# Kernel tail reworked: the third cross layer as split float32r matmuls, with the first top-layer matmuls moved ahead and the dense inputs staged in other buffers

A Trainium2 kernel in raw Bass, reviewed for correctness before it was run.

## The reference

~~~python
import numpy as np
import jax
import jax.numpy as jnp
def _softmax(x, axis=-1):
    return jax.nn.softmax(x, axis=axis)
def _gelu(x):
    return jax.nn.gelu(x, approximate=True)
def _silu(x):
    return jax.nn.silu(x)
def _sigmoid(x):
    return jax.nn.sigmoid(x)
def _layernorm(x, axis=-1, eps=1e-05):
    m = jnp.mean(x, axis=axis, keepdims=True)
    v = jnp.var(x, axis=axis, keepdims=True)
    return (x - m) / jnp.sqrt(v + eps)
def _scatter_add(tgt, idx, src, axis=0):
    return tgt.at[idx].add(src)
def _segment_sum(src, seg, n):
    return jax.ops.segment_sum(src, seg, n)
kernel_name = 'mk_dlrm_tower_d1_rec_r8_13831d'
def setup_inputs(seed: int=0):
    np.random.seed(seed)
    _w = jnp.asarray
    def _rec_inputs():
        import jax
        import jax.numpy as jnp
        _tk = jax.random.key(seed)
        dense_ctx = jax.random.normal(jax.random.fold_in(_tk, 190), (512, 16), jnp.float32)
        ids = jnp.stack([jax.random.randint(jax.random.fold_in(_tk, 200 + f), (512,), 0, v, jnp.int32) for f, v in enumerate([125000, 12500, 12500, 1000, 1250, 1000, 1000, 1250, 125000, 1250, 1000, 1250, 12500, 1000, 1250, 12500, 1250, 1250, 125000, 1250, 125000, 1250, 125000, 12500, 12500, 125000, 1000, 1250, 125000, 1250, 12500, 125000, 1250, 125000, 1250, 125000, 125000, 125000, 1250])], axis=1)
        tbl_0 = 0.05 * jax.random.normal(jax.random.fold_in(_tk, 500 + 0), (125000, 16), jnp.float32)
        tbl_1 = 0.05 * jax.random.normal(jax.random.fold_in(_tk, 500 + 1), (12500, 16), jnp.float32)
        tbl_2 = 0.05 * jax.random.normal(jax.random.fold_in(_tk, 500 + 2), (12500, 16), jnp.float32)
        tbl_3 = 0.05 * jax.random.normal(jax.random.fold_in(_tk, 500 + 3), (1000, 16), jnp.float32)
        tbl_4 = 0.05 * jax.random.normal(jax.random.fold_in(_tk, 500 + 4), (1250, 16), jnp.float32)
        tbl_5 = 0.05 * jax.random.normal(jax.random.fold_in(_tk, 500 + 5), (1000, 16), jnp.float32)
        tbl_6 = 0.05 * jax.random.normal(jax.random.fold_in(_tk, 500 + 6), (1000, 16), jnp.float32)
        tbl_7 = 0.05 * jax.random.normal(jax.random.fold_in(_tk, 500 + 7), (1250, 16), jnp.float32)
        tbl_8 = 0.05 * jax.random.normal(jax.random.fold_in(_tk, 500 + 8), (125000, 16), jnp.float32)
        tbl_9 = 0.05 * jax.random.normal(jax.random.fold_in(_tk, 500 + 9), (1250, 16), jnp.float32)
        tbl_10 = 0.05 * jax.random.normal(jax.random.fold_in(_tk, 500 + 10), (1000, 16), jnp.float32)
        tbl_11 = 0.05 * jax.random.normal(jax.random.fold_in(_tk, 500 + 11), (1250, 16), jnp.float32)
        tbl_12 = 0.05 * jax.random.normal(jax.random.fold_in(_tk, 500 + 12), (12500, 16), jnp.float32)
        tbl_13 = 0.05 * jax.random.normal(jax.random.fold_in(_tk, 500 + 13), (1000, 16), jnp.float32)
        tbl_14 = 0.05 * jax.random.normal(jax.random.fold_in(_tk, 500 + 14), (1250, 16), jnp.float32)
        tbl_15 = 0.05 * jax.random.normal(jax.random.fold_in(_tk, 500 + 15), (12500, 16), jnp.float32)
        tbl_16 = 0.05 * jax.random.normal(jax.random.fold_in(_tk, 500 + 16), (1250, 16), jnp.float32)
        tbl_17 = 0.05 * jax.random.normal(jax.random.fold_in(_tk, 500 + 17), (1250, 16), jnp.float32)
        tbl_18 = 0.05 * jax.random.normal(jax.random.fold_in(_tk, 500 + 18), (125000, 16), jnp.float32)
        tbl_19 = 0.05 * jax.random.normal(jax.random.fold_in(_tk, 500 + 19), (1250, 16), jnp.float32)
        tbl_20 = 0.05 * jax.random.normal(jax.random.fold_in(_tk, 500 + 20), (125000, 16), jnp.float32)
        tbl_21 = 0.05 * jax.random.normal(jax.random.fold_in(_tk, 500 + 21), (1250, 16), jnp.float32)
        tbl_22 = 0.05 * jax.random.normal(jax.random.fold_in(_tk, 500 + 22), (125000, 16), jnp.float32)
        tbl_23 = 0.05 * jax.random.normal(jax.random.fold_in(_tk, 500 + 23), (12500, 16), jnp.float32)
        tbl_24 = 0.05 * jax.random.normal(jax.random.fold_in(_tk, 500 + 24), (12500, 16), jnp.float32)
        tbl_25 = 0.05 * jax.random.normal(jax.random.fold_in(_tk, 500 + 25), (125000, 16), jnp.float32)
        tbl_26 = 0.05 * jax.random.normal(jax.random.fold_in(_tk, 500 + 26), (1000, 16), jnp.float32)
        tbl_27 = 0.05 * jax.random.normal(jax.random.fold_in(_tk, 500 + 27), (1250, 16), jnp.float32)
        tbl_28 = 0.05 * jax.random.normal(jax.random.fold_in(_tk, 500 + 28), (125000, 16), jnp.float32)
        tbl_29 = 0.05 * jax.random.normal(jax.random.fold_in(_tk, 500 + 29), (1250, 16), jnp.float32)
        tbl_30 = 0.05 * jax.random.normal(jax.random.fold_in(_tk, 500 + 30), (12500, 16), jnp.float32)
        tbl_31 = 0.05 * jax.random.normal(jax.random.fold_in(_tk, 500 + 31), (125000, 16), jnp.float32)
        tbl_32 = 0.05 * jax.random.normal(jax.random.fold_in(_tk, 500 + 32), (1250, 16), jnp.float32)
        tbl_33 = 0.05 * jax.random.normal(jax.random.fold_in(_tk, 500 + 33), (125000, 16), jnp.float32)
        tbl_34 = 0.05 * jax.random.normal(jax.random.fold_in(_tk, 500 + 34), (1250, 16), jnp.float32)
        tbl_35 = 0.05 * jax.random.normal(jax.random.fold_in(_tk, 500 + 35), (125000, 16), jnp.float32)
        tbl_36 = 0.05 * jax.random.normal(jax.random.fold_in(_tk, 500 + 36), (125000, 16), jnp.float32)
        tbl_37 = 0.05 * jax.random.normal(jax.random.fold_in(_tk, 500 + 37), (125000, 16), jnp.float32)
        tbl_38 = 0.05 * jax.random.normal(jax.random.fold_in(_tk, 500 + 38), (1250, 16), jnp.float32)
        _rk = jax.random.fold_in(_tk, 7)
        W_top1 = 0.05 * jax.random.normal(jax.random.fold_in(_tk, 801), (400, 512), jnp.float32)
        W_top2 = 0.0441942 * jax.random.normal(jax.random.fold_in(_tk, 802), (512, 256), jnp.float32)
        W_top3 = 0.0625 * jax.random.normal(jax.random.fold_in(_tk, 803), (256, 1), jnp.float32)
        b_top1 = jnp.zeros((512,), jnp.float32)
        b_top2 = jnp.zeros((256,), jnp.float32)
        return (dense_ctx, ids, tbl_0, tbl_1, tbl_2, tbl_3, tbl_4, tbl_5, tbl_6, tbl_7, tbl_8, tbl_9, tbl_10, tbl_11, tbl_12, tbl_13, tbl_14, tbl_15, tbl_16, tbl_17, tbl_18, tbl_19, tbl_20, tbl_21, tbl_22, tbl_23, tbl_24, tbl_25, tbl_26, tbl_27, tbl_28, tbl_29, tbl_30, tbl_31, tbl_32, tbl_33, tbl_34, tbl_35, tbl_36, tbl_37, tbl_38, W_top1, b_top1, W_top2, b_top2, W_top3)
    dense_ctx, ids, tbl_0, tbl_1, tbl_2, tbl_3, tbl_4, tbl_5, tbl_6, tbl_7, tbl_8, tbl_9, tbl_10, tbl_11, tbl_12, tbl_13, tbl_14, tbl_15, tbl_16, tbl_17, tbl_18, tbl_19, tbl_20, tbl_21, tbl_22, tbl_23, tbl_24, tbl_25, tbl_26, tbl_27, tbl_28, tbl_29, tbl_30, tbl_31, tbl_32, tbl_33, tbl_34, tbl_35, tbl_36, tbl_37, tbl_38, W_top1, b_top1, W_top2, b_top2, W_top3 = _rec_inputs()
    def _L0_rec_setup():
        import jax, jax.numpy as jnp
        import numpy as np
        B, F0, D = (256, 39, 16)
        CROSS = [128, 128, 128]
        key = jax.random.key(seed)
        k0, k1, k2, k3 = jax.random.split(key, 4)
        inputs = jax.random.normal(k0, (B, F0, D), dtype=jnp.float32)
        f0 = jax.random.normal(k1, (F0 * F0, CROSS[0]), dtype=jnp.float32) * 0.05
        f1 = jax.random.normal(k2, (CROSS[0] * F0, CROSS[1]), dtype=jnp.float32) * 0.05
        f2 = jax.random.normal(k3, (CROSS[1] * F0, CROSS[2]), dtype=jnp.float32) * 0.05
        return {'inputs': inputs, 'f0': f0, 'f1': f1, 'f2': f2}
    _L0_rec_all = _L0_rec_setup()
    _L0_rec_in = {k: v for k, v in _L0_rec_all.items() if k in ('f0', 'f1', 'f2')}
    del _L0_rec_all
    return {'dense_ctx': dense_ctx, 'ids': ids, 'tbl_0': tbl_0, 'tbl_1': tbl_1, 'tbl_2': tbl_2, 'tbl_3': tbl_3, 'tbl_4': tbl_4, 'tbl_5': tbl_5, 'tbl_6': tbl_6, 'tbl_7': tbl_7, 'tbl_8': tbl_8, 'tbl_9': tbl_9, 'tbl_10': tbl_10, 'tbl_11': tbl_11, 'tbl_12': tbl_12, 'tbl_13': tbl_13, 'tbl_14': tbl_14, 'tbl_15': tbl_15, 'tbl_16': tbl_16, 'tbl_17': tbl_17, 'tbl_18': tbl_18, 'tbl_19': tbl_19, 'tbl_20': tbl_20, 'tbl_21': tbl_21, 'tbl_22': tbl_22, 'tbl_23': tbl_23, 'tbl_24': tbl_24, 'tbl_25': tbl_25, 'tbl_26': tbl_26, 'tbl_27': tbl_27, 'tbl_28': tbl_28, 'tbl_29': tbl_29, 'tbl_30': tbl_30, 'tbl_31': tbl_31, 'tbl_32': tbl_32, 'tbl_33': tbl_33, 'tbl_34': tbl_34, 'tbl_35': tbl_35, 'tbl_36': tbl_36, 'tbl_37': tbl_37, 'tbl_38': tbl_38, 'W_top1': W_top1, 'b_top1': b_top1, 'W_top2': W_top2, 'b_top2': b_top2, 'W_top3': W_top3, 'L0_rec_f0': _L0_rec_in['f0'], 'L0_rec_f1': _L0_rec_in['f1'], 'L0_rec_f2': _L0_rec_in['f2']}
def reference(dense_ctx, ids, tbl_0, tbl_1, tbl_2, tbl_3, tbl_4, tbl_5, tbl_6, tbl_7, tbl_8, tbl_9, tbl_10, tbl_11, tbl_12, tbl_13, tbl_14, tbl_15, tbl_16, tbl_17, tbl_18, tbl_19, tbl_20, tbl_21, tbl_22, tbl_23, tbl_24, tbl_25, tbl_26, tbl_27, tbl_28, tbl_29, tbl_30, tbl_31, tbl_32, tbl_33, tbl_34, tbl_35, tbl_36, tbl_37, tbl_38, W_top1, b_top1, W_top2, b_top2, W_top3, L0_rec_f0, L0_rec_f1, L0_rec_f2):
    import jax
    import jax.numpy as jnp
    def _L0_rec_ref(inputs, f0, f1, f2):
        import jax, jax.numpy as jnp
        import numpy as np
        B, F0, D = (256, 39, 16)
        CROSS = [128, 128, 128]
        filters = [f0, f1, f2]
        x0 = inputs
        xk = inputs
        outs = []
        for W in filters:
            b, f, d = x0.shape
            g = xk.shape[1]
            z = jnp.einsum('bfd,bgd->bfgd', x0, xk).reshape(b, f * g, d)
            cur = jnp.einsum('bpd,pm->bmd', z, W)
            outs.append(cur)
            xk = cur
        result = jnp.concatenate(outs, axis=1)
        return jnp.sum(result, axis=-1)
    e = jnp.stack([tbl_0[ids[:, 0]], tbl_1[ids[:, 1]], tbl_2[ids[:, 2]], tbl_3[ids[:, 3]], tbl_4[ids[:, 4]], tbl_5[ids[:, 5]], tbl_6[ids[:, 6]], tbl_7[ids[:, 7]], tbl_8[ids[:, 8]], tbl_9[ids[:, 9]], tbl_10[ids[:, 10]], tbl_11[ids[:, 11]], tbl_12[ids[:, 12]], tbl_13[ids[:, 13]], tbl_14[ids[:, 14]], tbl_15[ids[:, 15]], tbl_16[ids[:, 16]], tbl_17[ids[:, 17]], tbl_18[ids[:, 18]], tbl_19[ids[:, 19]], tbl_20[ids[:, 20]], tbl_21[ids[:, 21]], tbl_22[ids[:, 22]], tbl_23[ids[:, 23]], tbl_24[ids[:, 24]], tbl_25[ids[:, 25]], tbl_26[ids[:, 26]], tbl_27[ids[:, 27]], tbl_28[ids[:, 28]], tbl_29[ids[:, 29]], tbl_30[ids[:, 30]], tbl_31[ids[:, 31]], tbl_32[ids[:, 32]], tbl_33[ids[:, 33]], tbl_34[ids[:, 34]], tbl_35[ids[:, 35]], tbl_36[ids[:, 36]], tbl_37[ids[:, 37]], tbl_38[ids[:, 38]]], axis=1)
    z = _L0_rec_ref(e, L0_rec_f0, L0_rec_f1, L0_rec_f2)
    z = z.reshape(z.shape[0], -1)
    h = jnp.concatenate([z, dense_ctx], axis=1)
    h = jnp.maximum(h @ W_top1 + b_top1, 0.0)
    h = jnp.maximum(h @ W_top2 + b_top2, 0.0)
    y = h @ W_top3
    return y
_drawn_inputs = setup_inputs
def setup_inputs(seed=0):
    import zlib
    import numpy as np
    out = dict(_drawn_inputs(seed))
    spreads = {'b_top1': (0.0, 0.606), 'b_top2': (0.0, 0.277)}
    factors = {'tbl_0': 4.509,
     'tbl_1': 5.386,
     'tbl_2': 4.883,
     'tbl_3': 4.85,
     'tbl_4': 4.601,
     'tbl_5': 5.189,
     'tbl_6': 4.726,
     'tbl_7': 5.001,
     'tbl_8': 4.654,
     'tbl_9': 4.774,
     'tbl_10': 4.887,
     'tbl_11': 4.596,
     'tbl_12': 4.591,
     'tbl_13': 4.516,
     'tbl_14': 4.54,
     'tbl_15': 4.704,
     'tbl_16': 5.168,
     'tbl_17': 4.831,
     'tbl_18': 5.114,
     'tbl_19': 5.088,
     'tbl_20': 4.816,
     'tbl_21': 4.712,
     'tbl_22': 4.611,
     'tbl_23': 4.922,
     'tbl_24': 4.428,
     'tbl_25': 4.716,
     'tbl_26': 4.528,
     'tbl_27': 5.025,
     'tbl_28': 4.306,
     'tbl_29': 4.847,
     'tbl_30': 5.014,
     'tbl_31': 4.45,
     'tbl_32': 5.172,
     'tbl_33': 4.855,
     'tbl_34': 4.718,
     'tbl_35': 4.548,
     'tbl_36': 4.839,
     'tbl_37': 5.321,
     'tbl_38': 4.76,
     'L0_rec_f1': 5.068,
     'L0_rec_f2': 8.0}
    for name, (base, spread) in spreads.items():
        noise = np.random.default_rng([zlib.crc32(name.encode()), seed]).standard_normal(out[name].shape)
        drawn = base * np.exp(spread * noise) if base else spread * noise
        out[name] = jnp.asarray(drawn.astype(out[name].dtype))
    for name, factor in factors.items():
        out[name] = (out[name] * factor).astype(out[name].dtype)
    return out
~~~

## The kernel before

This version passed the check below.

~~~python
from contextlib import ExitStack
import concourse.bass as bass
from concourse import mybir
F32 = mybir.dt.float32
F32R = mybir.dt.float32r
I32 = mybir.dt.int32
ALU = mybir.AluOpType
ACT = mybir.ActivationFunctionType
AX = mybir.AxisListType
P = 128
F = 39
D = 16
B = 512
M = 128
TB = P // D
NT = B // TB
GT = 4
NG = NT // GT
BT = B // P
SHIFTS = (F + 1) // 2
EXT = F + SHIFTS - 1
JC = 3
KC = JC * F
NC1 = -(-SHIFTS // JC)
KLAST = SHIFTS * F - (NC1 - 1) * KC
BANK = 512
FB = BANK // M
NB = -(-F // FB)
RING = 4
ACT_BANKS = (1, 2, 4, 5, 7, 8)
POOL_SUMS = 4
DVE_BANKS = tuple(b for b in range(NB) if b not in ACT_BANKS)
NA = len(ACT_BANKS)
DVE_ADDS = NA - POOL_SUMS + 1
FG = F + 1
L1_AHEAD = 2
DEPTH = L1_AHEAD * GT + 1
H1, H2 = 512, 256
NDENSE = 16
BATCH = NT // BT
GATHERS = 3
TRANSPOSE_AT = {(0, 3): 0, (0, 8): 1, (1, 3): 2, (1, 8): 3, (2, 3): 4, (2, 8): 5, (3, 3): 6}
LAYER1_AT = {(1, 1): 0, (1, 6): 1, (2, 1): 2, (2, 6): 3, (3, 1): 4, (3, 6): 5, (3, 9): 6}
TRANSPOSE_AT_FIRST = {(0, 8): 0, (1, 1): 1, (1, 6): 2, (2, 1): 3, (2, 6): 4, (3, 1): 5, (3, 4): 6}
LAYER1_AT_FIRST = {(1, 3): 0, (1, 8): 1, (2, 3): 2, (2, 8): 3, (3, 2): 4, (3, 6): 5, (3, 9): 6}
PAIRS_EARLY = (None, 1, 3, 5)
PAIRS_LATE = (0, 2, 4, 6)
GRAM_LAG = 2
GRAM_AFTER = 0
GRAM_COPY = 1
BLOCK_RANK = 3
COPY_CUR1 = 4
CLOSE_AFTER = ((0, 1), (2,), (3, 4), ())
def fields(b):
    return range(b * FB, min(F, (b + 1) * FB))
def chunks_beside(group):
    first = isinstance(group, int) and group == 0
    return (TRANSPOSE_AT_FIRST, LAYER1_AT_FIRST) if first else (TRANSPOSE_AT, LAYER1_AT)
def split_after(tile, bank):
    later = [b for b in DVE_BANKS if b >= bank + 2]
    return (tile, later[0]) if later else (tile + 1, DVE_BANKS[0])
DVE_PER_TILE = sum(len(fields(b)) for b in DVE_BANKS)
def dve_products_through(b):
    return sum(len(fields(x)) for x in DVE_BANKS if x <= b)
def cin_tower(nc, ids, tables, w0a, w0b, f1, f2, dense_t, w_top1, b_top1, w_top2, b_top2, w_top3,
              consts, scratch, y):
    with ExitStack() as ctx:
        def sb(name, shape, dt=F32):
            return ctx.enter_context(nc.sbuf_tensor(name, shape, dt))
        def ps(name, shape):
            return ctx.enter_context(nc.psum_tensor(name, shape, F32))
        def sem(name):
            return ctx.enter_context(nc.semaphore(name))
        idx = sb("idx", [P, BT, F], I32)
        one = sb("one", [P, 1])
        idx_batch = sb("idx_batch", [P, F], I32)
        looked = sb("looked", [P, F, D])
        ext = sb("ext", [P, D, EXT])
        const_sb = sb("const_sb", [P, P + TB])
        identity = const_sb[:, 0:P]
        same_sample = const_sb[:, P:P + TB]
        ws_hi = sb("ws_hi", [KC, NC1 * M], F32R)
        ws_lo = sb("ws_lo", [KC, NC1 * M], F32R)
        w1_hi = sb("w1_hi", [P, F * M], F32R)
        w1_lo = sb("w1_lo", [P, F * M], F32R)
        w2 = sb("w2", [P, F, M])
        wt3 = sb("wt3", [P, H2 // P])
        bt1 = sb("bt1", [P, H1 // P])
        bt2 = sb("bt2", [P, H2 // P])
        e_pairs = sb("e_pairs", [P, GT, EXT])
        e_tile = sb("e_tile", [P, GT, EXT])
        pair_prod = sb("pair_prod", [P, 2, GT, KC])
        z_hi = sb("z_hi", [KC, 2, GT * P], F32R)
        z_lo = sb("z_lo", [KC, 2, GT * P], F32R)
        cur1 = sb("cur1", [P, GT * P])
        cur1_hi = sb("cur1_hi", [P, GT, P], F32R)
        cur1_lo = sb("cur1_lo", [P, GT, P], F32R)
        act_prod = sb("act_prod", [P, NA, BANK])
        act_sum = sb("act_sum", [P, BANK])
        pool_sum = sb("pool_sum", [P, 2, BANK])
        dve_acc = sb("dve_acc", [P, 2, FB, M])
        dve_fold = sb("dve_fold", [P, FB // 2, M])
        cur2 = sb("cur2", [P, 2, M])
        e_block = sb("e_block", [P, 2, FG, TB])
        gram = sb("gram", [P, FG, B])
        w1_raw = gram[:, 0:-(-F * M // B), :].rearrange("p a b -> p (a b)")[:, 0:F * M]
        z1 = sb("z1", [P, B])
        ws_a = gram[0:KC, 34:36, :].rearrange("p a b -> p (a b)")[:, 0:NC1 * M]
        ws_b = gram[0:KC, 32:34, :].rearrange("p a b -> p (a b)")[:, 0:NC1 * M]
        wt1 = sb("wt1", [P, 3, H1])
        wt2 = act_prod[:, H1 // P:H1 // P + 2, :].rearrange("p a (b n) -> p (a b) n", n=H2)
        dense = pool_sum[0:NDENSE, 1, :]
        wt1_dense = cur1[0:NDENSE, :]
        h1 = act_prod[:, 0:H1 // P, :]
        h2 = dve_acc[:, :, :, :].rearrange("p c j m -> p c (j m)")
        z3 = act_sum
        y_sb = pool_sum[0:1, 0, :]
        l2 = [ps(f"l2_{r}", [P, BANK]) for r in range(RING)]
        xp = [ps(f"xp_{r}", [P, BANK]) for r in range(2)]
        l1 = ps("l1", [P, BANK])
        gm = ps("gm", [P, BANK])
        ids_in = sem("ids_in")
        consts_in = sem("consts_in")
        w0_in = sem("w0_in")
        w1_in = sem("w1_in")
        w2_in = sem("w2_in")
        weights_in = sem("weights_in")
        top_in = sem("top_in")
        one_made = sem("one_made")
        idx_copied = sem("idx_copied")
        gathered = sem("gathered")
        ext_main = sem("ext_main")
        ext_made = sem("ext_made")
        scratch_written = sem("scratch_written")
        e_pairs_in = sem("e_pairs_in")
        e_tile_in = [sem(f"e_tile_in_{q}") for q in range(GT)]
        ws_made = sem("ws_made")
        w1_hi_made = sem("w1_hi_made")
        w1_lo_made = sem("w1_lo_made")
        block_ones = sem("block_ones")
        pairs_made = sem("pairs_made")
        transposed = sem("transposed")
        z_copied = sem("z_copied")
        z_split = sem("z_split")
        layer1_chunks = sem("layer1_chunks")
        cur1_copied = sem("cur1_copied")
        z1_made = sem("z1_made")
        hi_made = sem("hi_made")
        lo_made = sem("lo_made")
        layer2_bank = sem("layer2_bank")
        act_products = sem("act_products")
        dve_products = sem("dve_products")
        pool_adds = sem("pool_adds")
        dve_adds = sem("dve_adds")
        dve_folds = sem("dve_folds")
        cur2_made = sem("cur2_made")
        block_made = sem("block_made")
        gram_done = sem("gram_done")
        gram_copied = sem("gram_copied")
        z3_done = sem("z3_done")
        z3_copied = sem("z3_copied")
        top1_done = sem("top1_done")
        h1_made = sem("h1_made")
        top2_done = sem("top2_done")
        h2_made = sem("h2_made")
        top3_done = sem("top3_done")
        y_copied = sem("y_copied")
        y_out = sem("y_out")
        block = ctx.enter_context(nc.Block())
        def wait(eng, s, value):
            if not (isinstance(value, int) and value <= 0):
                eng.wait_ge(s, value)
        def groups(eng, body):
            first, last = 1, NG - 3
            for i in range(first):
                body(i, lambda n: n < NT)
            with eng.Fori(first, last) as i:
                body(i, lambda n: True)
            for i in range(last, NG):
                body(i, lambda n: n < NT)
        def slots_before(group, c):
            return group * NC1 + (c - 1 if c >= 2 else -1 if c == 1 else 0)
        def chunk_shifts(c):
            return min(JC, SHIFTS - c * JC)
        def wait_then(eng, s, value):
            eng.wait_ge(ids_in, 16)
            wait(eng, s, value)
        def batches(eng, body):
            for m in range(BATCH):
                body(m, m, 0)
            with eng.Fori(1, BT - 1) as t:
                for s in range(BATCH):
                    body(t * BATCH + s, s, t)
            for m in range((BT - 1) * BATCH, NT + DEPTH):
                body(m, m % BATCH, BT - 1)
        def make_pairs(eng, product, group, c):
            if c == 0:
                eng.wait_ge(e_pairs_in, 16 * (group + 1))
            wait(eng, transposed, slots_before(group, c))
            kc = chunk_shifts(c)
            e = e_pairs[:, :, :]
            row = list(e.ap[0])
            product(pair_prod[:, c % 2, :, 0:kc * F].rearrange("p t (k f) -> p t k f", f=F),
                    bass.AP(e.tensor, e.offset, [row, [EXT, GT], [0, kc], [1, F]]),
                    bass.AP(e.tensor, e.offset + c * JC, [row, [EXT, GT], [1, kc], [1, F]]),
                    ALU.mult).then_inc(pairs_made, 1)
        scratch_rows = scratch.rearrange("b (d f) -> (b d) f", f=EXT)
        @block.sync
        def _(sp):
            sp.dma_start(idx[:, :, :], ids.rearrange("(t p) f -> p t f", p=P)).then_inc(ids_in, 16)
            sp.dma_start(w1_raw.rearrange("g (f h) -> g f h", h=M),
                         f1.rearrange("(f g) h -> g f h", g=M)).then_inc(w1_in, 16)
            sp.dma_start(w2[:, :, :], f2.rearrange("(f h) m -> h f m", h=M)).then_inc(w2_in, 16)
            def write_batch(t):
                wait_then(sp, ext_made, t + 1)
                sp.dma_start(scratch[bass.ds(t * P, P), :],
                             ext[:, :, :].rearrange("p d f -> p (d f)")).then_inc(scratch_written, 16)
            group_rows = scratch_rows.rearrange("(g t p) f -> g p t f", t=GT, p=P)
            def load_pairs(group):
                sp.dma_start(e_pairs[:, :, :], group_rows[bass.ds(group, 1), :, :, :]
                             .rearrange("a p t f -> (a p) t f")).then_inc(e_pairs_in, 16)
            def load_tile(n, q):
                sp.dma_start(e_tile[:, q, :], scratch_rows[bass.ds(n * P, P), :]).then_inc(e_tile_in[q], 16)
            def loads(m, s, batch):
                n = m - DEPTH
                if s == BATCH - 2 and (not isinstance(m, int) or m < NT - GT):
                    write_batch(batch + 1)
                if s % GT == GT - 1 and (not isinstance(m, int) or m < NT - GT):
                    if s == BATCH - 1:
                        sp.wait_ge(scratch_written, 16 * (batch + 2))
                    group = batch * (BATCH // GT) + s // GT + 1
                    wait_then(sp, pairs_made, group * NC1)
                    load_pairs(group)
                if not isinstance(m, int) or 0 <= n < NT - GT:
                    wait_then(sp, cur2_made, n + 1)
                    load_tile(n + GT, (s - DEPTH) % GT)
            write_batch(0)
            sp.wait_ge(scratch_written, 16)
            load_pairs(0)
            for n in range(GT):
                load_tile(n, n)
            batches(sp, loads)
            sp.wait_ge(cur2_made, NT)
            sp.dma_start(wt2, w_top2.rearrange("(c p) n -> p c n", p=P)).then_inc(top_in, 16)
            sp.dma_start(wt1_dense, w_top1[3 * M:, :]).then_inc(top_in, 16)
            sp.dma_start(dense, dense_t).then_inc(top_in, 16)
            sp.wait_ge(y_copied, 1)
            sp.dma_start(y.rearrange("b o -> o b"), y_sb).then_inc(y_out, 16)
            sp.wait_ge(y_out, 16)
        @block.gpsimd
        def _(pool):
            pool.wait_ge(ids_in, 16)
            def take_indices(t):
                wait_then(pool, ext_made, t)
                nc.gpsimd.tensor_copy(idx_batch[:, :], idx[:, bass.ds(t, 1), :]
                                      .rearrange("p a f -> p (a f)")).then_inc(idx_copied, 1)
                pool.wait_ge(idx_copied, t + 1)
            def gather(f):
                nc.gpsimd.indirect_dma_start(
                    out=looked[:, f, :], out_offset=None, in_=tables[f],
                    in_offset=bass.IndirectOffsetOnAxis(ap=idx_batch[:, f:f + 1], axis=0),
                ).then_inc(gathered, 16)
            def extend(t):
                pool.wait_ge(gathered, (t + 1) * 16 * F)
                wait(pool, scratch_written, t * 16)
                for made, cols, n in ((ext_main, slice(0, F), F), (ext_made, slice(F, EXT), EXT - F)):
                    if made is ext_made:
                        pool.wait_ge(ext_main, t + 1)
                    nc.gpsimd.tensor_tensor(ext[:, :, cols], looked[:, 0:n, :].rearrange("p f d -> p d f"),
                                            one[:, :].unsqueeze(2).to_broadcast([P, D, n]),
                                            ALU.mult).then_inc(made, 1)
            def sum_act(n, par, a):
                adds = POOL_SUMS - 1
                pool.wait_ge(act_products, n * NA + a + 2)
                wait(pool, pool_adds, n * adds + a)
                if a == adds - 1:
                    wait(pool, dve_adds, (n - 1) * DVE_ADDS)
                nc.gpsimd.tensor_tensor(pool_sum[:, par, :] if a == adds - 1 else act_sum[:, :],
                                        act_sum[:, :] if a else act_prod[:, 0, :],
                                        act_prod[:, a + 1, :], ALU.add).then_inc(pool_adds, 1)
            take_indices(0)
            nc.gpsimd.memset(one[:, :], 1.0).then_inc(one_made, 1)
            for f in range(F):
                gather(f)
            pool.wait_ge(one_made, 1)
            def body(m, s, batch):
                n = m - DEPTH
                real = not isinstance(m, int)
                more = real or batch < BT - 1
                if more and s == 0:
                    take_indices(batch + 1)
                gathers = list(range(s * GATHERS, min(F, (s + 1) * GATHERS))) if more else []
                if more and s == BATCH - 2:
                    extend(batch + 1)
                if real or n >= 0:
                    par = (s - DEPTH) % 2
                if gathers and s > 0:
                    gather(gathers.pop(0))
                group = batch * (BATCH // GT) + s // GT
                pairs = real or L1_AHEAD * GT <= m < NT
                if pairs and PAIRS_EARLY[s % GT] is not None:
                    make_pairs(pool, nc.gpsimd.tensor_tensor, group, PAIRS_EARLY[s % GT])
                if real or n >= 0:
                    for a in range(POOL_SUMS - 1):
                        sum_act(n, par, a)
                        if gathers:
                            gather(gathers.pop(0))
                for f in gathers:
                    gather(f)
                if pairs:
                    make_pairs(pool, nc.gpsimd.tensor_tensor, group, PAIRS_LATE[s % GT])
            batches(pool, body)
        @block.scalar
        def _(act):
            act.dma_start(const_sb[:, :], consts).then_inc(consts_in, 16)
            act.dma_start(ws_a, w0a.rearrange("p c m -> p (c m)")).then_inc(w0_in, 16)
            act.dma_start(ws_b, w0b.rearrange("p c m -> p (c m)")).then_inc(w0_in, 16)
            act.dma_start(wt1[:, :, :], w_top1[0:3 * M, :].rearrange("(c p) n -> p c n", p=P)).then_inc(weights_in, 16)
            act.dma_start(wt3[:, :], w_top3).then_inc(weights_in, 16)
            act.dma_start(bt1[:, :], b_top1).then_inc(weights_in, 16)
            act.dma_start(bt2[:, :], b_top2).then_inc(weights_in, 16)
            act.wait_ge(w1_in, 16)
            nc.scalar.copy(w1_hi[:, :], w1_raw).then_inc(w1_hi_made, 1)
            def copy_z(group, c):
                wait(act, layer1_chunks, slots_before(group, c))
                act.wait_ge(transposed, group * NC1 + c + 1)
                k = chunk_shifts(c) * F
                nc.scalar.copy(z_hi[0:k, c % 2, :], xp[c % 2][0:k, :]).then_inc(z_copied, 1)
            def copy_cur1(group):
                act.wait_ge(layer1_chunks, (group + 1) * NC1)
                wait(act, lo_made, GT * group)
                wait(act, z1_made, group)
                nc.scalar.copy(cur1[:, :], l1[:, :]).then_inc(cur1_copied, 1)
            for c in range(NC1):
                copy_z(0, c)
            copy_cur1(0)
            def copy_gram(n):
                act.wait_ge(gram_done, n + 1)
                if isinstance(n, int) and n == 0:
                    act.wait_ge(w1_lo_made, 1)
                nc.scalar.copy(gram[:, :, bass.ds(n * TB, TB)],
                               gm[:, 0:FG * TB].rearrange("p (f b) -> p f b", b=TB)).then_inc(gram_copied, 1)
            def body(i, there):
                for q in range(GT):
                    n = i * GT + q
                    act.wait_ge(e_tile_in[q], 16 * (i + 1))
                    first = isinstance(n, int) and n == 0
                    second_group = list(range(NC1)) if first else []
                    for r, b in enumerate(ACT_BANKS):
                        while second_group and second_group[0] < b:
                            copy_z(1, second_group.pop(0))
                        act.wait_ge(layer2_bank, n * NB + b + 1)
                        if r < POOL_SUMS:
                            wait(act, pool_adds, (n - 1) * (POOL_SUMS - 1) + max(r, 1))
                        else:
                            wait(act, dve_adds, (n - 1) * DVE_ADDS + r - POOL_SUMS + 1)
                        for j, f in enumerate(fields(b)):
                            last = nc.scalar.activation(act_prod[:, r, j * M:(j + 1) * M],
                                                        l2[(q * NB + b) % RING][:, j * M:(j + 1) * M],
                                                        ACT.Copy, scale=e_tile[:, q, f:f + 1])
                        last.then_inc(act_products, 1)
                        if b == GRAM_COPY and not (isinstance(n, int) and n < GRAM_LAG):
                            copy_gram(n - GRAM_LAG)
                        if r == (NA - 1 if first else COPY_CUR1) and q == 0 and there(n + GT):
                            copy_cur1(i + 1)
                        for at, c in chunks_beside(i)[0].items():
                            if (at[0] == q and (r == 0 or at[1] > ACT_BANKS[r - 1])
                                    and at[1] <= b and there(n + L1_AHEAD * GT)):
                                copy_z(i + L1_AHEAD, c)
            groups(act, body)
            for n in range(NT - GRAM_LAG, NT):
                copy_gram(n)
            act.wait_ge(z3_done, 1)
            nc.scalar.copy(z3[:, :], gm[:, :]).then_inc(z3_copied, 1)
            act.wait_ge(weights_in, 16 * 4)
            for c in range(H1 // P):
                act.wait_ge(top1_done, c + 1)
                nc.scalar.activation(h1[:, c, :], l2[c][:, :], ACT.Relu, bias=bt1[:, c:c + 1]).then_inc(h1_made, 1)
            for c in range(H2 // P):
                act.wait_ge(top2_done, c + 1)
                nc.scalar.activation(h2[:, c, :], xp[c][:, :], ACT.Relu, bias=bt2[:, c:c + 1]).then_inc(h2_made, 1)
            act.wait_ge(top3_done, 1)
            nc.scalar.copy(y_sb, l1[0:1, :]).then_inc(y_copied, 1)
        @block.vector
        def _(dve):
            dve.wait_ge(w0_in, 32)
            nc.vector.tensor_tensor(ws_a, ws_a, ws_b, ALU.add).then_inc(ws_made, 1)
            dve.wait_ge(ws_made, 1)
            nc.vector.tensor_copy(ws_hi[:, :], ws_a).then_inc(ws_made, 1)
            dve.wait_ge(ws_made, 2)
            nc.vector.tensor_tensor(ws_lo[:, :], ws_a, ws_hi[:, :].bitcast(F32), ALU.subtract).then_inc(ws_made, 1)
            dve.wait_ge(consts_in, 16)
            for par in range(2):
                nc.vector.tensor_copy(e_block[:, par, F, :], same_sample).then_inc(block_ones, 1)
            dve.wait_ge(w1_hi_made, 1)
            nc.vector.tensor_tensor(w1_lo[:, :], w1_raw, w1_hi[:, :].bitcast(F32),
                                    ALU.subtract).then_inc(w1_lo_made, 1)
            def split_hi(n, q, group):
                dve.wait_ge(cur1_copied, group + 1)
                wait(dve, layer2_bank, (n - GT + 1) * NB)
                nc.vector.tensor_copy(cur1_hi[:, q, :], cur1[:, q * P:(q + 1) * P]).then_inc(hi_made, 1)
            def split_lo(n, q):
                dve.wait_ge(hi_made, n + 1)
                nc.vector.tensor_tensor(cur1_lo[:, q, :], cur1[:, q * P:(q + 1) * P],
                                        cur1_hi[:, q, :].bitcast(F32), ALU.subtract).then_inc(lo_made, 1)
            def split_z(group, c):
                wait(dve, layer1_chunks, slots_before(group, c))
                dve.wait_ge(z_copied, group * NC1 + c + 1)
                k = chunk_shifts(c) * F
                nc.vector.tensor_tensor(z_lo[0:k, c % 2, :], xp[c % 2][0:k, :],
                                        z_hi[0:k, c % 2, :].bitcast(F32), ALU.subtract).then_inc(z_split, 1)
            def sum_cur1(group):
                nc.vector.tensor_reduce(z1[:, bass.ts(group, GT * TB)],
                                        cur1[:, :].rearrange("p (b d) -> p b d", d=D),
                                        AX.X, ALU.add).then_inc(z1_made, 1)
            dve.wait_ge(gathered, 16 * F)
            nc.vector.tensor_copy(ext[:, :, 0:F], looked[:, :, :].rearrange("p f d -> p d f")).then_inc(ext_main, 1)
            dve.wait_ge(ext_main, 1)
            nc.vector.tensor_copy(ext[:, :, F:EXT], looked[:, 0:EXT - F, :]
                                  .rearrange("p f d -> p d f")).then_inc(ext_made, 1)
            for c in range(2):
                make_pairs(dve, nc.vector.tensor_tensor, 0, c)
            for c in range(NC1):
                if c + 2 < NC1:
                    make_pairs(dve, nc.vector.tensor_tensor, 0, c + 2)
                split_z(0, c)
            for c in range(2):
                make_pairs(dve, nc.vector.tensor_tensor, 1, c)
            for n in range(GT - 1):
                split_hi(n, n, 0)
                split_lo(n, n)
            sum_cur1(0)
            def add_banks(n, par, r, share):
                if r == 0:
                    dve.wait_ge(dve_products, (n + 1) * DVE_PER_TILE)
                else:
                    dve.wait_ge(dve_adds, n * DVE_ADDS + r)
                acc = dve_acc[:, par, :, :].rearrange("p j m -> p (j m)")
                nc.vector.tensor_tensor(acc, acc, share, ALU.add).then_inc(dve_adds, 1)
            def close(n, par, step):
                if step < NA - POOL_SUMS:
                    dve.wait_ge(act_products, n * NA + POOL_SUMS + step + 1)
                    add_banks(n, par, step, act_prod[:, POOL_SUMS + step, :])
                elif step == DVE_ADDS - 1:
                    dve.wait_ge(pool_adds, (n + 1) * (POOL_SUMS - 1))
                    add_banks(n, par, step, pool_sum[:, par, :])
                elif step == DVE_ADDS:
                    dve.wait_ge(dve_adds, (n + 1) * DVE_ADDS)
                    nc.vector.tensor_tensor(dve_fold[:, :, :], dve_acc[:, par, 0:FB // 2, :],
                                            dve_acc[:, par, FB // 2:FB, :], ALU.add).then_inc(dve_folds, 1)
                elif step == DVE_ADDS + 1:
                    dve.wait_ge(dve_folds, n + 1)
                    wait(dve, gram_done, n - 1)
                    nc.vector.tensor_tensor(cur2[:, par, :], dve_fold[:, 0, :], dve_fold[:, 1, :],
                                            ALU.add).then_inc(cur2_made, 1)
            def make_block(n, par, q):
                wait(dve, gram_done, n - 1)
                nc.vector.tensor_tensor(e_block[:, par, 0:F, :],
                                        e_tile[:, q, 0:F].unsqueeze(2).to_broadcast([P, F, TB]),
                                        same_sample.unsqueeze(1).to_broadcast([P, F, TB]),
                                        ALU.mult).then_inc(block_made, 1)
            def body(i, there):
                for q in range(GT):
                    n = i * GT + q
                    par = q % 2
                    dve.wait_ge(e_tile_in[q], 16 * (i + 1))
                    done = 0
                    second_group = list(range(NC1)) if isinstance(n, int) and n == 0 else []
                    for r, b in enumerate(DVE_BANKS):
                        while second_group and second_group[0] < b:
                            c = second_group.pop(0)
                            if c + 2 < NC1:
                                make_pairs(dve, nc.vector.tensor_tensor, 1, c + 2)
                            split_z(1, c)
                        dve.wait_ge(layer2_bank, n * NB + b + 1)
                        for j, f in enumerate(fields(b)):
                            acc = dve_acc[:, par, j, :]
                            part = l2[(q * NB + b) % RING][:, j * M:(j + 1) * M]
                            if r == 0:
                                nc.vector.tensor_scalar(acc, part, e_tile[:, q, f:f + 1], None,
                                                        ALU.mult).then_inc(dve_products, 1)
                            else:
                                dve.wait_ge(dve_products, n * DVE_PER_TILE + done - FB + 1)
                                nc.vector.scalar_tensor_tensor(acc, part, e_tile[:, q, f:f + 1], acc,
                                                               ALU.mult, ALU.add).then_inc(dve_products, 1)
                            done += 1
                        for at, c in chunks_beside(i)[0].items():
                            if split_after(*at) == (q, b) and there((i + L1_AHEAD) * GT):
                                split_z(i + L1_AHEAD, c)
                        if not (isinstance(n, int) and n == 0):
                            for step in CLOSE_AFTER[r]:
                                close(n - 1, 1 - par, step)
                        if r == 1 and there(n + GT - 1):
                            split_hi(n + GT - 1, (q + GT - 1) % GT, i + (q + GT - 1) // GT)
                        if r == 2 and there(n + GT - 1):
                            split_lo(n + GT - 1, (q + GT - 1) % GT)
                        if r == BLOCK_RANK:
                            make_block(n, par, q)
                        if r == 3 and q == 1 and there(n + GT):
                            sum_cur1(i + 1)
            groups(dve, body)
            for step in range(DVE_ADDS + 2):
                close(NT - 1, 1, step)
        @block.tensor
        def _(pe):
            def transpose(group, c):
                pe.wait_ge(pairs_made, group * NC1 + c + 1)
                wait(pe, z_split, slots_before(group, c))
                k = chunk_shifts(c) * F
                for t in range(GT):
                    last = nc.tensor.transpose(xp[c % 2][0:k, t * P:(t + 1) * P],
                                               pair_prod[:, c % 2, t, 0:k], identity)
                last.then_inc(transposed, 1)
            def layer1(group, c):
                if c == 0:
                    wait(pe, cur1_copied, group)
                pe.wait_ge(z_split, group * NC1 + c + 1)
                k = chunk_shifts(c) * F
                cols = slice(c * M, (c + 1) * M)
                nc.tensor.matmul(l1[:, :], ws_lo[0:k, cols], z_hi[0:k, c % 2, :], start=(c == 0), stop=False)
                nc.tensor.matmul(l1[:, :], ws_hi[0:k, cols], z_lo[0:k, c % 2, :], start=False, stop=False)
                nc.tensor.matmul(l1[:, :], ws_hi[0:k, cols], z_hi[0:k, c % 2, :], start=False,
                                 stop=(c == NC1 - 1)).then_inc(layer1_chunks, 1)
            def chunk_step(group, c):
                if c < NC1:
                    transpose(group, c)
                if c > 0:
                    layer1(group, c - 1)
            def gram_tile(n, par):
                pe.wait_ge(cur2_made, n + 1)
                pe.wait_ge(block_made, n + 1)
                wait(pe, gram_copied, n)
                nc.tensor.matmul(gm[:, 0:FG * TB], cur2[:, par, :],
                                 e_block[:, par, :, :].rearrange("p f b -> p (f b)"),
                                 start=True, stop=True).then_inc(gram_done, 1)
            def bank_is_free(n, b):
                dn, b = (0, b - RING) if b >= RING else (-1, b - RING + NB)
                if b in ACT_BANKS:
                    wait(pe, act_products, (n + dn) * NA + ACT_BANKS.index(b) + 1)
                else:
                    wait(pe, dve_products, (n + dn) * DVE_PER_TILE + dve_products_through(b))
            pe.wait_ge(consts_in, 16)
            pe.wait_ge(ws_made, 3)
            for c in range(NC1 + 1):
                chunk_step(0, c)
            pe.wait_ge(w1_lo_made, 1)
            def body(i, there):
                for q in range(GT):
                    n = i * GT + q
                    pe.wait_ge(lo_made, n + 1)
                    for b in range(NB):
                        bank = l2[(q * NB + b) % RING]
                        bank_is_free(n, b)
                        cols = slice(b * BANK, b * BANK + len(fields(b)) * M)
                        out = bank[:, 0:len(fields(b)) * M]
                        nc.tensor.matmul(out, cur1_hi[:, q, :], w1_lo[:, cols], start=True, stop=False)
                        nc.tensor.matmul(out, cur1_lo[:, q, :], w1_hi[:, cols], start=False, stop=False)
                        nc.tensor.matmul(out, cur1_hi[:, q, :], w1_hi[:, cols], start=False,
                                         stop=True).then_inc(layer2_bank, 1)
                        if b == GRAM_AFTER and not (isinstance(n, int) and n < GRAM_LAG):
                            gram_tile(n - GRAM_LAG, (q + GRAM_LAG) % 2)
                        if isinstance(n, int) and n == 0 and b <= NC1:
                            chunk_step(1, b)
                        transpose_at, layer1_at = chunks_beside(i)
                        if there(n + L1_AHEAD * GT):
                            if (q, b) in transpose_at:
                                transpose(i + L1_AHEAD, transpose_at[q, b])
                            if (q, b) in layer1_at:
                                layer1(i + L1_AHEAD, layer1_at[q, b])
            groups(pe, body)
            for n in range(NT - GRAM_LAG, NT):
                gram_tile(n, n % 2)
            pe.wait_ge(w2_in, 16)
            pe.wait_ge(gram_copied, NT)
            for f in range(F):
                last = nc.tensor.matmul(gm[:, :], w2[:, f, :], gram[:, f, :], start=(f == 0), stop=(f == F - 1))
            last.then_inc(z3_done, 1)
            pe.wait_ge(weights_in, 16 * 4)
            pe.wait_ge(top_in, 16 * 3)
            pe.wait_ge(z1_made, NG)
            for c in range(H1 // P):
                bank_is_free(NT, c)
                cols = slice(c * P, (c + 1) * P)
                nc.tensor.matmul(l2[c][:, :], wt1[:, 0, cols], z1[:, :], start=True, stop=False)
                nc.tensor.matmul(l2[c][:, :], wt1[:, 1, cols], gram[:, F, :], start=False, stop=False)
                nc.tensor.matmul(l2[c][:, :], wt1_dense[:, cols], dense[:, :], start=False, stop=False)
                if c == 0:
                    pe.wait_ge(z3_copied, 1)
                nc.tensor.matmul(l2[c][:, :], wt1[:, 2, cols], z3[:, :], start=False,
                                 stop=True).then_inc(top1_done, 1)
            for c in range(H2 // P):
                for k in range(H1 // P):
                    pe.wait_ge(h1_made, k + 1)
                    last = nc.tensor.matmul(xp[c][:, :], wt2[:, k, c * P:(c + 1) * P], h1[:, k, :],
                                            start=(k == 0), stop=(k == H1 // P - 1))
                last.then_inc(top2_done, 1)
            for c in range(H2 // P):
                pe.wait_ge(h2_made, c + 1)
                last = nc.tensor.matmul(l1[0:1, :], wt3[:, c:c + 1], h2[:, c, :], start=(c == 0),
                                        stop=(c == H2 // P - 1))
            last.then_inc(top3_done, 1)
def kernel(**inputs):
    import numpy as np
    import concourse.bacc as bacc
    from concourse.bass_utils import run_bass_kernel_spmd
    nc = bacc.Bacc("TRN2", target_bir_lowering=False, num_devices=1)
    arrays = {}
    def given(name, a):
        a = np.ascontiguousarray(a)
        arrays[name] = a
        return nc.dram_tensor(name, a.shape, mybir.dt.from_np(a.dtype), kind="ExternalInput").ap()
    f0 = np.asarray(inputs["L0_rec_f0"])
    c, j, f = np.meshgrid(np.arange(NC1), np.arange(JC), np.arange(F), indexing="ij")
    k = JC * c + j
    other = (f + k) % F
    padded = np.concatenate([f0, np.zeros((1, M), f0.dtype)])
    one = np.where(k < SHIFTS, f * F + other, F * F).reshape(NC1, KC).T
    two = np.where((k < SHIFTS) & (k > 0), other * F + f, F * F).reshape(NC1, KC).T
    consts = np.concatenate([np.eye(P, dtype=np.float32),
                             np.repeat(np.eye(TB, dtype=np.float32), D, axis=0)], axis=1)
    args = dict(
        ids=given("ids", inputs["ids"]),
        tables=[given(f"tbl_{t}", inputs[f"tbl_{t}"]) for t in range(F)],
        w0a=given("w0a", padded[one]),
        w0b=given("w0b", padded[two]),
        f1=given("f1", inputs["L0_rec_f1"]),
        f2=given("f2", inputs["L0_rec_f2"]),
        dense_t=given("dense_t", np.asarray(inputs["dense_ctx"]).T),
        w_top1=given("w_top1", inputs["W_top1"]),
        b_top1=given("b_top1", np.asarray(inputs["b_top1"]).reshape(H1 // P, P).T),
        w_top2=given("w_top2", inputs["W_top2"]),
        b_top2=given("b_top2", np.asarray(inputs["b_top2"]).reshape(H2 // P, P).T),
        w_top3=given("w_top3", np.asarray(inputs["W_top3"]).reshape(H2 // P, P).T),
        consts=given("consts", consts),
        scratch=nc.dram_tensor("scratch", (B, D * EXT), F32, kind="Internal").ap(),
        y=nc.dram_tensor("y", (B, 1), F32, kind="ExternalOutput").ap(),
    )
    cin_tower(nc, **args)
    r = run_bass_kernel_spmd(nc, [arrays], core_ids=[0])
    return r.results[0]["y"]
~~~

## The change

The closing product of `w2` with `gram` was 39 plain fp32 matmuls. It becomes three float32r matmuls per field on high and low parts, as the first two layers already do. ACT and Pool split `w2` into the retired `w1_hi`/`w1_lo`, while ACT and DVE split `gram` field by field through a ring of three buffers made from `z_hi`/`z_lo` and `cur1_hi`/`cur1_lo`. The parts of the first top layer that do not need `z3` run earlier, around the last two gram tiles. The dense weights and inputs move into `ext` and `looked`, so their load no longer waits for `cur2_made`.

~~~diff
--- before.py
+++ after.py
@@ -34,8 +34,9 @@
 DVE_ADDS = NA - POOL_SUMS + 1
 FG = F + 1
 L1_AHEAD = 2
 DEPTH = L1_AHEAD * GT + 1
+SPLIT_FIELDS = 8
 H1, H2 = 512, 256
 NDENSE = 16
 BATCH = NT // BT
 GATHERS = 3
@@ -50,8 +51,9 @@
 GRAM_COPY = 1
 BLOCK_RANK = 3
 COPY_CUR1 = 4
 CLOSE_AFTER = ((0, 1), (2,), (3, 4), ())
+W2_CHUNKS = [slice(f * M, min(F, f + SPLIT_FIELDS) * M) for f in range(0, F, SPLIT_FIELDS)]
 def fields(b):
     return range(b * FB, min(F, (b + 1) * FB))
 def chunks_beside(group):
     first = isinstance(group, int) and group == 0
@@ -89,10 +91,10 @@
         bt2 = sb("bt2", [P, H2 // P])
         e_pairs = sb("e_pairs", [P, GT, EXT])
         e_tile = sb("e_tile", [P, GT, EXT])
         pair_prod = sb("pair_prod", [P, 2, GT, KC])
-        z_hi = sb("z_hi", [KC, 2, GT * P], F32R)
-        z_lo = sb("z_lo", [KC, 2, GT * P], F32R)
+        z_hi = sb("z_hi", [P, 2, GT * P], F32R)
+        z_lo = sb("z_lo", [P, 2, GT * P], F32R)
         cur1 = sb("cur1", [P, GT * P])
         cur1_hi = sb("cur1_hi", [P, GT, P], F32R)
         cur1_lo = sb("cur1_lo", [P, GT, P], F32R)
         act_prod = sb("act_prod", [P, NA, BANK])
@@ -108,10 +110,13 @@
         ws_a = gram[0:KC, 34:36, :].rearrange("p a b -> p (a b)")[:, 0:NC1 * M]
         ws_b = gram[0:KC, 32:34, :].rearrange("p a b -> p (a b)")[:, 0:NC1 * M]
         wt1 = sb("wt1", [P, 3, H1])
         wt2 = act_prod[:, H1 // P:H1 // P + 2, :].rearrange("p a (b n) -> p (a b) n", n=H2)
-        dense = pool_sum[0:NDENSE, 1, :]
-        wt1_dense = cur1[0:NDENSE, :]
+        dense = looked[0:NDENSE, :, :].rearrange("p f d -> p (f d)")[:, 0:B]
+        wt1_dense = ext[0:NDENSE, :, :].rearrange("p d f -> p (d f)")[:, 0:H1]
+        w2_hi, w2_lo = w1_hi, w1_lo
+        gram_hi = [z_hi[:, 0, :], z_hi[:, 1, :], cur1_hi[:, :, :].rearrange("p q m -> p (q m)")]
+        gram_lo = [z_lo[:, 0, :], z_lo[:, 1, :], cur1_lo[:, :, :].rearrange("p q m -> p (q m)")]
         h1 = act_prod[:, 0:H1 // P, :]
         h2 = dve_acc[:, :, :, :].rearrange("p c j m -> p c (j m)")
         z3 = act_sum
         y_sb = pool_sum[0:1, 0, :]
@@ -124,8 +129,9 @@
         w0_in = sem("w0_in")
         w1_in = sem("w1_in")
         w2_in = sem("w2_in")
         weights_in = sem("weights_in")
+        dense_in = sem("dense_in")
         top_in = sem("top_in")
         one_made = sem("one_made")
         idx_copied = sem("idx_copied")
         gathered = sem("gathered")
@@ -156,9 +162,13 @@
         cur2_made = sem("cur2_made")
         block_made = sem("block_made")
         gram_done = sem("gram_done")
         gram_copied = sem("gram_copied")
-        z3_done = sem("z3_done")
+        w2_hi_made = sem("w2_hi_made")
+        w2_lo_made = sem("w2_lo_made")
+        gram_hi_made = sem("gram_hi_made")
+        gram_lo_made = sem("gram_lo_made")
+        z3_fields = sem("z3_fields")
         z3_copied = sem("z3_copied")
         top1_done = sem("top1_done")
         h1_made = sem("h1_made")
         top2_done = sem("top2_done")
@@ -239,12 +249,14 @@
             load_pairs(0)
             for n in range(GT):
                 load_tile(n, n)
             batches(sp, loads)
+            sp.wait_ge(ext_made, BT)
+            sp.wait_ge(scratch_written, 16 * BT)
+            sp.dma_start(wt1_dense, w_top1[3 * M:, :]).then_inc(dense_in, 16)
+            sp.dma_start(dense, dense_t).then_inc(dense_in, 16)
             sp.wait_ge(cur2_made, NT)
             sp.dma_start(wt2, w_top2.rearrange("(c p) n -> p c n", p=P)).then_inc(top_in, 16)
-            sp.dma_start(wt1_dense, w_top1[3 * M:, :]).then_inc(top_in, 16)
-            sp.dma_start(dense, dense_t).then_inc(top_in, 16)
             sp.wait_ge(y_copied, 1)
             sp.dma_start(y.rearrange("b o -> o b"), y_sb).then_inc(y_out, 16)
             sp.wait_ge(y_out, 16)
         @block.gpsimd
@@ -309,8 +321,12 @@
                     gather(f)
                 if pairs:
                     make_pairs(pool, nc.gpsimd.tensor_tensor, group, PAIRS_LATE[s % GT])
             batches(pool, body)
+            for c, cols in enumerate(W2_CHUNKS):
+                pool.wait_ge(w2_hi_made, c + 1)
+                nc.gpsimd.tensor_tensor(w2_lo[:, cols], w2[:, :, :].rearrange("p f m -> p (f m)")[:, cols],
+                                        w2_hi[:, cols].bitcast(F32), ALU.subtract).then_inc(w2_lo_made, 1)
         @block.scalar
         def _(act):
             act.dma_start(const_sb[:, :], consts).then_inc(consts_in, 16)
             act.dma_start(ws_a, w0a.rearrange("p c m -> p (c m)")).then_inc(w0_in, 16)
@@ -367,11 +383,21 @@
                             if (at[0] == q and (r == 0 or at[1] > ACT_BANKS[r - 1])
                                     and at[1] <= b and there(n + L1_AHEAD * GT)):
                                 copy_z(i + L1_AHEAD, c)
             groups(act, body)
-            for n in range(NT - GRAM_LAG, NT):
-                copy_gram(n)
-            act.wait_ge(z3_done, 1)
+            act.wait_ge(w2_in, 16)
+            act.wait_ge(layer2_bank, NT * NB)
+            for c, cols in enumerate(W2_CHUNKS):
+                nc.scalar.copy(w2_hi[:, cols],
+                               w2[:, :, :].rearrange("p f m -> p (f m)")[:, cols]).then_inc(w2_hi_made, 1)
+                if c == 0:
+                    copy_gram(NT - 2)
+            copy_gram(NT - 1)
+            act.wait_ge(gram_copied, NT)
+            for f in range(F):
+                wait(act, z3_fields, f - len(gram_hi) + 1)
+                nc.scalar.copy(gram_hi[f % len(gram_hi)], gram[:, f, :]).then_inc(gram_hi_made, 1)
+            act.wait_ge(z3_fields, F)
             nc.scalar.copy(z3[:, :], gm[:, :]).then_inc(z3_copied, 1)
             act.wait_ge(weights_in, 16 * 4)
             for c in range(H1 // P):
                 act.wait_ge(top1_done, c + 1)
@@ -500,8 +526,13 @@
                             sum_cur1(i + 1)
             groups(dve, body)
             for step in range(DVE_ADDS + 2):
                 close(NT - 1, 1, step)
+            for f in range(F):
+                dve.wait_ge(gram_hi_made, f + 1)
+                nc.vector.tensor_tensor(gram_lo[f % len(gram_lo)], gram[:, f, :],
+                                        gram_hi[f % len(gram_hi)].bitcast(F32),
+                                        ALU.subtract).then_inc(gram_lo_made, 1)
         @block.tensor
         def _(pe):
             def transpose(group, c):
                 pe.wait_ge(pairs_made, group * NC1 + c + 1)
@@ -567,28 +598,36 @@
                                 transpose(i + L1_AHEAD, transpose_at[q, b])
                             if (q, b) in layer1_at:
                                 layer1(i + L1_AHEAD, layer1_at[q, b])
             groups(pe, body)
-            for n in range(NT - GRAM_LAG, NT):
-                gram_tile(n, n % 2)
-            pe.wait_ge(w2_in, 16)
+            def top1(weights, x, start=False, stop=False):
+                for c in range(H1 // P):
+                    if start:
+                        bank_is_free(NT, c)
+                    last = nc.tensor.matmul(l2[c][:, :], weights[:, c * P:(c + 1) * P], x, start=start, stop=stop)
+                    if stop:
+                        last.then_inc(top1_done, 1)
+            pe.wait_ge(weights_in, 16 * 4)
+            pe.wait_ge(z1_made, NG)
+            top1(wt1[:, 0, :], z1[:, :], start=True)
+            gram_tile(NT - 2, 0)
+            pe.wait_ge(dense_in, 16 * 2)
+            top1(wt1_dense, dense)
+            gram_tile(NT - 1, 1)
             pe.wait_ge(gram_copied, NT)
+            top1(wt1[:, 1, :], gram[:, F, :])
             for f in range(F):
-                last = nc.tensor.matmul(gm[:, :], w2[:, f, :], gram[:, f, :], start=(f == 0), stop=(f == F - 1))
-            last.then_inc(z3_done, 1)
-            pe.wait_ge(weights_in, 16 * 4)
-            pe.wait_ge(top_in, 16 * 3)
-            pe.wait_ge(z1_made, NG)
-            for c in range(H1 // P):
-                bank_is_free(NT, c)
-                cols = slice(c * P, (c + 1) * P)
-                nc.tensor.matmul(l2[c][:, :], wt1[:, 0, cols], z1[:, :], start=True, stop=False)
-                nc.tensor.matmul(l2[c][:, :], wt1[:, 1, cols], gram[:, F, :], start=False, stop=False)
-                nc.tensor.matmul(l2[c][:, :], wt1_dense[:, cols], dense[:, :], start=False, stop=False)
-                if c == 0:
-                    pe.wait_ge(z3_copied, 1)
-                nc.tensor.matmul(l2[c][:, :], wt1[:, 2, cols], z3[:, :], start=False,
-                                 stop=True).then_inc(top1_done, 1)
+                cols = slice(f * M, (f + 1) * M)
+                hi, lo = gram_hi[f % len(gram_hi)], gram_lo[f % len(gram_lo)]
+                pe.wait_ge(w2_lo_made, f // SPLIT_FIELDS + 1)
+                pe.wait_ge(gram_hi_made, f + 1)
+                nc.tensor.matmul(gm[:, :], w2_lo[:, cols], hi, start=(f == 0), stop=False)
+                nc.tensor.matmul(gm[:, :], w2_hi[:, cols], hi, start=False, stop=False)
+                pe.wait_ge(gram_lo_made, f + 1)
+                nc.tensor.matmul(gm[:, :], w2_hi[:, cols], lo, start=False, stop=(f == F - 1)).then_inc(z3_fields, 1)
+            pe.wait_ge(z3_copied, 1)
+            top1(wt1[:, 2, :], z3[:, :], stop=True)
+            pe.wait_ge(top_in, 16)
             for c in range(H2 // P):
                 for k in range(H1 // P):
                     pe.wait_ge(h1_made, k + 1)
                     last = nc.tensor.matmul(xp[c][:, :], wt2[:, k, c * P:(c + 1) * P], h1[:, k, :],
~~~

## The check

The check is the build for the chip, then a run in the instruction-level simulator with its race detector on. The run must end, and the outputs must be finite and agree with the reference within bounds. The ways it can end:

A. it passes
B. a data race: two accesses to the same memory (SBUF, PSUM or DRAM) that nothing orders, a PSUM bank conflict among them
C. a semaphore race: a wait that different increments can meet, or an increment or clear that is not ordered with a wait and can change what the wait sees
D. deadlock or hang: instructions wait on each other for ever, whether the build finds the cycle, the simulator stops, or the run times out
E. NaN or inf turns up in an output or on the way
F. wrong values: finite, but they differ from the reference by more than the check allows
G. a read of memory that was never written or still holds another tile's data, or an access out of bounds
H. the build refuses the kernel: no space, an operand or instruction that the hardware rules do not allow, or a check of the builder such as low-precision accumulation
I. the chip stops the program with an error

## The review, before the run

The tail reuses many retired buffers, so aliasing carries the most risk.

**`w2_hi`/`w2_lo` over `w1_hi`/`w1_lo`.** The last readers are PE's layer-2 matmuls. ACT waits `layer2_bank >= NT * NB` = 640. The increment sits on the third matmul of a bank, so the 640th covers the earlier reads of `w1_lo` in PE order. Pool writes `w2_lo` only after `w2_hi_made >= c + 1`, and so inherits both that wait and `w2_in`. `W2_CHUNKS` gives five slices ending at 1024, 2048, 3072, 4096 and 4992. PE waits `f // SPLIT_FIELDS + 1`, at most 5. Safe.

**`gram_hi`/`gram_lo` ring.** Before writing field f, ACT waits `z3_fields >= f - 2`, which is completion of field f-3, the previous user of that slot. The increment is on the third matmul, the one that reads `lo`. That matmul waited for `gram_lo_made`, so DVE's read of the old `hi` is also finished. DVE's overwrite of `gram_lo` is ordered through `gram_hi_made`. For f = 0, 1, 2 the value is not positive and `wait` skips it. Earlier uses of `z_hi`, `z_lo`, `cur1_hi` and `cur1_lo` precede the 640th `layer2_bank`; ACT's last `copy_cur1` also saw all `layer1_chunks`. The z buffers now have 128 partitions, each slot is fully written before it is read, and bytes per partition are unchanged.

**`gram`.** ACT waits for its own `gram_copied >= NT` before reading it back. DVE inherits that through `gram_hi_made`, and PE waits for it directly.

**`dense` and `wt1_dense`.** `looked` has 39·16 = 624 words per partition and `ext` has 928, so 512 fit. `ext_made` counts one from DVE and three from Pool, reaching `BT` = 4. `extend(3)` waits for every gather, and its second instruction waits for `ext_main`, so reads of `looked` are finished. `scratch_written >= 64` covers all four reads of `ext` by the scratch DMAs. Two DMAs give `dense_in` 32, the value waited for. `top_in` now receives one DMA and is waited for at 16.

**PSUM.** `bank_is_free(NT, c)` maps c = 0..3 to banks 6..9 of tile 63. That tile has q = 3, so (30 + b) % 4 gives `l2[0..3]`, which matches. Each `l2` bank has one `start=True`, then three accumulations, the last with `stop=True`. The interleaved gram tiles use `gm`, another bank. The first z3 matmul restarts `gm` after `gram_copied >= 64`. ACT reads it after `z3_fields >= 39`.

**Deadlock.**
- PE's `gram_tile(62)` needs `cur2_made` 63, `block_made` 63 and `gram_copied` 62, all produced inside the main loops.
- ACT copies the first w2 chunk and then runs `copy_gram(62)`. This gives the 63 that `gram_tile(63)` needs.
- SP reaches the dense loads after its last tile load, which needs only `cur2_made` 60.
- DVE closes tile 63 before it waits for any `gram_hi_made`.
- Pool finishes its sums before it waits for `w2_hi_made`.
- No cycle remains, and three free ring slots start the z3 loop.

**Other aliases.** `wt2` still waits for `cur2_made >= NT`. `z3` in `act_sum`, `h1` and `h2` keep their earlier order, because `gram_tile(63)` still precedes z3.

**Numerics.** The products hi·hi + hi·lo + lo·hi drop only lo·lo, the scheme both earlier layers use. Field and weight indexing match the old loop, and the top-layer chunks keep their pairing with `z1`, `gram[:, F, :]`, `z3` and `dense`.

**Least trusted place.** `nc.gpsimd.tensor_tensor(w2_lo[:, cols], ...)` is the first Pool instruction to write a float32r tile; until now only DVE and ACT did. Shapes match and the `bitcast(F32)` read has precedent, but no earlier line shows that the builder accepts this output dtype on Pool.

A 86%, B 4%, C 1%, D 1%, E 0.5%, F 1.5%, G 1%, H 4.5%, I 0.5%.

Forecast: A.

## The result

The version passed the check.

## Why

The pass fits the code: each reused buffer is guarded by a wait that also covers its earlier readers. No run with a wait left out is shown, so every broken variant below was not run.

**w2 halves in the layer-2 weights.** `w2_hi, w2_lo = w1_hi, w1_lo` overwrites weights that PE reads for 64 tiles of 10 banks. `act.wait_ge(layer2_bank, NT * NB)` waits for 640, and the increment sits on the last of the three matmuls of a bank. Pool inherits that order through `pool.wait_ge(w2_hi_made, c + 1)`. ACT's main loop has already waited for 639, which leaves only bank 9 of tile 63, the reader of columns 4608 to 4991. The one w2 chunk that covers those columns also stands after `copy_gram(NT - 2)`, whose wait for `gram_done` 63 follows every layer-2 matmul in PE order. So the wait for 640 states the order outright, but it is not the order's only source.

**The ring of three.** ACT writes the high part of field f after `wait(act, z3_fields, f - len(gram_hi) + 1)`, that is, `z3_fields >= f - 2`. This means field f-3 is complete, and f-3 was the slot's last user. The increment is on the matmul that reads `lo`, and that matmul waited for `gram_lo_made`. So one count frees both halves and also covers DVE's read of the old `hi`. A value one lower would let ACT overwrite a slot in use. Putting `z3_fields` on the second matmul would leave `lo` unprotected.

**Dense inputs.** They can now load before the last tiles close. SP has waited only for `cur2_made` 60 by then, so the new homes matter. `looked` and `ext` are finished once `ext_made` is 4 and `scratch_written` is 64. The second extend instruction follows a wait on `ext_main`, so `ext_made` covers both reads of `looked`. Had the early load kept `pool_sum[0:NDENSE, 1, :]`, it could have hit the half that tile 63, of parity 1, still uses.

**Early top-layer matmuls.** `top1(..., start=True)` opens the four `l2` banks while ACT and DVE may still be draining tile 63. `bank_is_free(NT, c)` maps c = 0..3 to banks 6 to 9 of that tile. With q = 3 these are `l2[0]` to `l2[3]`. Only the first of the four calls passes `start=True`; a second one would drop the `z1` share. The gram tiles and the z3 sum use `gm`, so they do not touch these open groups.

**Order without a cycle.** `gram_tile(NT - 2, 0)` needs `gram_copied` 62, which ACT's main loop supplies. `gram_tile(NT - 1, 1)` needs 63, which `copy_gram(NT - 2)` supplies after the first w2 chunk. DVE's close of tile 63 needs `gram_done` 62, which PE's main loop supplies, so it does not depend on the moved gram tiles. If the field loop on ACT stood before `copy_gram(NT - 1)`, its own wait for `gram_copied` 64 could never be met.

**Builder.** Pool's `tensor_tensor` into a float32r tile has no precedent in the earlier version. The pass shows that the build accepts it.

**Numerics.** Of the four products of the parts, the code leaves out lo·lo, as in the first two layers; whether a low part is itself rounded in its float32r tile is not shown. The pass shows that the result lies within bounds. It does not show how wide the margin is, nor that the low parts are needed to meet the bound. No timing is shown either.

## On a chip

The pass leaves open how closely the simulator's float32r rounding matches the chip's, and how much of the error bound the split uses; nothing shown settles either. The PSUM page of the Trainium skill says that accumulate bits persist from earlier kernels. By the code, each accumulation group in the new tail begins with `start=True`, so leftover bits should not matter, but no chip run is shown.

## The review in hindsight

The forecast was right. The deciding step was the ring count: "ACT waits `z3_fields >= f - 2`, which is completion of field f-3". It was joined to the remark that the counted matmul is the one that reads `lo`, which closes ACT's and DVE's reuse of a slot with one semaphore. The mapping of `bank_is_free(NT, c)` to `l2[0..3]` and the walk through `gram_copied` 62 and 63 closed the other two serious risks with numbers.

The place it trusted least, Pool writing a float32r tile, was a fair doubt, because no line of the earlier version has Pool do so; the build accepted it.

The thinnest part is the numerics. The review rests on both earlier layers using the same three products and gives no error estimate for a sum over 39 fields of 128 terms. It also does not say why `dense` had to leave `pool_sum` once the load moved ahead of `cur2_made`; it only shows that the new homes are safe.

## What to carry to other kernels

When a kernel's tail takes over buffers from its main loop, find the last reader of each buffer on every engine, and check that the waits in the new writer's chain cover them all. In a ring with separate high and low halves, put the freeing increment on a compute instruction that comes, in its engine's order for that engine's own compute reads or through a wait, after every read of either half on every engine, and work out which earlier use each wait value completes. When a load moves earlier, check again whether its destination is still in use at the new point. When accumulation groups are opened early, map each to its physical bank and confirm that its last reader is waited for and that, while the group is open, only its first matmul into that bank has `start=True`.
